# A change to a kernel

A Trainium2 kernel in raw Bass. Each change is traced through the code before it is run; then its result is given, and at the end why.

## The inputs

From the reference program:

~~~python
kernel_name = 'mk_recurrent_d1_jaxref_r8_971093'
_drawn_inputs = setup_inputs
def setup_inputs(seed: int=0):
    np.random.seed(seed)
    _w = jnp.asarray
    def _L0_attn_setup():
        import jax, jax.numpy as jnp
        import numpy as np
        B, C, D, H = (2, 256, 128, 16)
        HE = D // H
        key = jax.random.key(seed)
        k1, k2, k3, k4, k5 = jax.random.split(key, 5)
        s = 0.02
        return {'x': jax.random.normal(k1, (B, C, D), dtype=jnp.float32), 'Wqkv': jax.random.normal(k2, (HE, 3 * HE), dtype=jnp.float32) * s, 'bqkv': jax.random.normal(k3, (3 * HE,), dtype=jnp.float32) * s, 'Wr': jax.random.normal(k4, (D, D), dtype=jnp.float32) * s, 'br': jax.random.normal(k5, (D,), dtype=jnp.float32) * s}
    _L0_attn_in = _L0_attn_setup()
    def _L0_ffn_setup():
        import jax, jax.numpy as jnp
        import numpy as np
        FP8_MAX = 448.0
        key = jax.random.key(seed)
        k_x, k_w, k_b = jax.random.split(key, 3)
        B, S, IN, OUT = (4, 1024, 128, 128)
        x = jax.random.normal(k_x, (B, S, IN), dtype=jnp.float32)
        w_fp32 = jax.random.normal(k_w, (OUT, IN), dtype=jnp.float32)
        weight_fp8 = w_fp32.astype(jnp.float8_e4m3fn).astype(jnp.float32)
        bias = jax.random.normal(k_b, (OUT,), dtype=jnp.float32)
        input_scale = jnp.ones((1,), dtype=jnp.float32)
        weight_scale = jnp.ones((1,), dtype=jnp.float32)
        return {'x': x, 'weight_fp8': weight_fp8, 'bias': bias, 'input_scale': input_scale, 'weight_scale': weight_scale}
    _L0_ffn_in = _L0_ffn_setup()
    _d = {'L0_attn_x': _L0_attn_in['x'], 'L0_attn_Wqkv': _L0_attn_in['Wqkv'], 'L0_attn_bqkv': _L0_attn_in['bqkv'], 'L0_attn_Wr': _L0_attn_in['Wr'], 'L0_attn_br': _L0_attn_in['br'], 'L0_ffn_weight_fp8': _L0_ffn_in['weight_fp8'], 'L0_ffn_bias': _L0_ffn_in['bias'], 'L0_ffn_input_scale': _L0_ffn_in['input_scale'], 'L0_ffn_weight_scale': _L0_ffn_in['weight_scale']}
    _x0 = _d['L0_attn_x']
    _d['L0_attn_x'] = jax.random.normal(jax.random.fold_in(jax.random.key(seed), 1), (4, 1024, 128), dtype=_x0.dtype)
    del _x0
    return _d
def setup_inputs(seed=0):
    import zlib
    import numpy as np
    out = dict(_drawn_inputs(seed))
    spreads = {}
    factors = {'L0_attn_Wqkv': 8.0, 'L0_ffn_bias': 4.136}
    for name, (base, spread) in spreads.items():
        noise = np.random.default_rng([zlib.crc32(name.encode()), seed]).standard_normal(out[name].shape)
        drawn = base * np.exp(spread * noise) if base else spread * noise
        out[name] = jnp.asarray(drawn.astype(out[name].dtype))
    for name, factor in factors.items():
        out[name] = (out[name] * factor).astype(out[name].dtype)
    return out
~~~

## The kernel

This version passes the check below. Parts that the changes do not touch are left out, as marked.

~~~python
from contextlib import ExitStack
import numpy as np
import concourse.bass as bass
from concourse import mybir
F32 = mybir.dt.float32
BF16 = mybir.dt.bfloat16
FP8 = mybir.dt.float8e4
I32 = mybir.dt.int32
ALU = mybir.AluOpType
ACT = mybir.ActivationFunctionType
AX = mybir.AxisListType
P = 128
B, C, D, H = 4, 1024, 128, 16
HE = D // H
TOK = B * C
NBLK = TOK // P
CB = C // P
G = 4
NG = H // G
STEPS = B * NG
PT = 512
PB = PT // P
PIECES = TOK // PT
NP3 = 3
# ... lines 25 to 32 left out
def score_units():
    units = []
    for half in (1, 0):
        blocks, rest = range(half * 4, half * 4 + 4), []
        for i in reversed(blocks):
            nk, first = i % 4, i - i % 4
# ... lines 39 to 51 left out
    for half in (1, 0):
# ... lines 53 to 60 left out
SU = score_units()
AU = attend_units()
# ... lines 63 to 83 left out
PREPARE = (
    {0: ["norm"], 2: ["fill xt"], 3: ["read xt"], 12: ["fill q"], 13: ["read q"], 15: ["fill k"],
     16: ["read k"], 18: ["split"], 20: ["scale"], 22: ["near"], 24: ["far"], 26: ["rescale"]},
    {0: ["fill v"], 1: ["read v"], 12: ["fill vt"], 13: ["read vt"], 16: ["fill suf"], 17: ["read suf"],
     20: ["fill ffn"], 21: ["read ffn"], 23: ["gate"]},
)
FINISH = (
    {17: ["divide"], 21: ["fill ot"], 22: ["read ot"], 25: ["fill y"], 26: ["read y"]},
    {},
)
AT = {"max 0": 0, "fill out 0": 6, "read out 0": 7, "fill rows 0": 9, "read rows 0": 10, "v": 24,
      "fill rows 1": 29, "read rows 1": 30, "fill out 1": 33, "read out 1": 34}
def step_order(parity):
    order = []
    def products(n):
        for back in (1, 0):
            for m in range(NPV):
                due = PV_UNITS[m][-1] + (LAG_MASKED if PV_UNITS[m][-1] in MASKED else LAG)
                if due == n + back * NAU:
                    order.append((-back, "PV", m))
                    if m + 1 in (NPV1, NPV):
                        order.append((-back, "SUMS", PV[m][0]))
    for n in range(NAU):
        order.append((0, "AU", n))
        for s in range(NSU * n // NAU, NSU * (n + 1) // NAU):
            order.append((1, "SU", s))
            if s == HALF1 - 1:
                order.append((1, "MAX", 1))
        products(n)
        if n == AT["max 0"]:
            order.append((0, "MAX", 0))
        for step, what, half in ((0, "rows", 0), (1, "rows", 1), (-1, "out", 0), (0, "out", 1)):
            for kind in ("FILL", "READ"):
                if n == AT[f"{kind.lower()} {what} {half}"]:
                    order.append((step, kind, what, half))
        order += [(0, "PREPARE", stage) for stage in PREPARE[parity].get(n, ())]
        order += [(0, "FINISH", stage) for stage in FINISH[parity].get(n, ())]
        if n == AT["v"]:
            order.append((1, "LOADV"))
        if n == AHALF1:
            order.append((2, "LOAD", 1))
        if n == NAU - 1:
            order.append((2, "LOAD", 0))
    return order
ORDER = [step_order(0), step_order(1)]
assert [e[2:] for e in ORDER[1] if e[1] == "FILL"][-1] == ("out", 1)
# ... lines 130 to 135 stand in the diff
    return not isinstance(count, int) or count >= least
def later_than_loop(p):
    return isinstance(p, int) and p >= PIECES - AHEAD
def events(u):
    for par in range(2):
        for step, what, *of in ORDER[par]:
            if what in ("PREPARE", "FINISH"):
                p = u + (AHEAD if what == "PREPARE" else -AHEAD)
                if not isinstance(u, int) or 0 <= p < PIECES:
                    yield what, p, None, of
            else:
                its = u + (par + step) // 2
                if not isinstance(u, int) or 0 <= its < PAIRS:
                    yield what, its, (par + step) % 2, of
# ... lines 150 to 167 stand in the diff
        yield "PREPARE", p, None, [stage]
    for step, what, *of in ORDER[1]:
        if step == 1:
            yield what, 0, 0, of
            for stage in THIRD.get(of[0], ()) if what == "SU" else ():
                yield "PREPARE", 1, None, [stage]
def events_left():
    for step, what, *of in ORDER[0]:
        if step == -1:
            if what == "FILL":
                for stage in LAST_FINISH[None]:
                    yield "FINISH", PIECES - AHEAD, None, [stage]
            yield what, PAIRS - 1, 1, of
    for stage in FINISH_ALL:
        yield "FINISH", PIECES - 1, None, [stage]
def program(nc, x, wqkv, bqkv, wr, br, wffn, bffn, iscale, wscale, out):
    ctx = ExitStack()
    with ctx:
# ... lines 186 to 193 left out
        split_dram = nc.dram_tensor("split_dram", (2, H, HE, NP3, NP3, TOK), BF16, kind="Internal").ap()
        x_all = sb("x_all", [P, NBLK, D])
        gate = sb("gate", [P, NBLK, D])
        v_all = sb("v_all", [P, NBLK, H, VC])
        num = sb("num", [P, NBLK, H, VC])
        q_op = sb("q_op", [P, 2, G, C], BF16)
        k_op = sb("k_op", [P, 2, G, C], BF16)
        v_op = sb("v_op", [P, 2, CB, G, 32])
        probs = sb("probs", [P, RING, PT])
        diag = sb("diag", [P, 2, 2, G, P])
        ident = sb("ident", [P, P])
        identb = sb("identb", [P, P], BF16)
        wrep = sb("wrep", [P, 3 * HE])
        wbd = sb("wbd", [P, 3, P])
        wbd_half = sb("wbd_half", [P, 3, P])
        bqk = sb("bqk", [P, 2])
        bv = sb("bv", [P, P])
        wr_sb = sb("wr_sb", [P, D])
        br_sb = sb("br_sb", [P, D])
        wf_raw = sb("wf_raw", [P, D])
        wf_dq = sb("wf_dq", [P, D])
        wf_t = sb("wf_t", [P, D])
        bf_sb = sb("bf_sb", [P, D])
        isc = sb("isc", [P, 1])
        risc = sb("risc", [P, 1])
        wsc = sb("wsc", [P, 1])
        stats = sb("stats", [P, NBLK, 6])
# ... lines 221 to 229 left out
        count_i = sb("count_i", [P, CB], I32)
        count = sb("count", [P, CB])
        xn = sb("xn", [P, PB, D])
        xn_t = sb("xn_t", [P, PT])
        qk_f = sb("qk_f", [P, 2, PT])
        qk_r = sb("qk_r", [P, 2, PT])
        qk_p = sb("qk_p", [P, 2, NP3, PT], BF16)
        v_p = sb("v_p", [P, PB, D])
        suf_t = sb("suf_t", [P, PT])
        carry = sb("carry", [P, PIECES + B])
        xs = sb("xs", [P, PT])
        xs_half = sb("xs_half", [P, PT])
        x_fine = sb("x_fine", [P, PT], FP8)
        x_pos = sb("x_pos", [P, PT], FP8)
        x_neg = sb("x_neg", [P, PT], FP8)
        x_far = sb("x_far", [P, PT])
        x_q = sb("x_q", [P, PT])
        x_dq = sb("x_dq", [P, PT])
        z = sb("z", [P, PB, D])
        th = sb("th", [P, PB, D])
        sig = sb("sig", [P, PB, D])
        tops = sb("tops", [P, 2, 4, G, 3])
        top = sb("top", [P, 2, 4, G])
        e0 = sb("e0", [P, 2, 2, 4, G])
        top_r = sb("top_r", [P, 2, 4, G])
        top_p = sb("top_p", [P, 2, 4, NP3, G], BF16)
        top_t = sb("top_t", [NP3 * G, 2, PT], BF16)
        sums_t = sb("sums_t", [P, 2, PT])
        scaled = sb("scaled", [P, 2, 4, G, VC])
        rden = sb("rden", [P, PB, H])
        o_p = sb("o_p", [P, PB, D])
        o_t = sb("o_t", [P, PT])
        y1 = sb("y1", [P, PB, D])
        y2 = sb("y2", [P, PB, D])
        y3 = sb("y3", [P, PB, D])
        st_ps = ps("st_ps", [P, STBANKS, PT])
        s_ps = ps("s_ps", [P, SBANKS, PT])
        pv_ps = ps("pv_ps", [P, PT])
        mix_ps = ps("mix_ps", [P, PT])
        mixb_ps = mix_ps[:, :].bitcast(BF16)
# ... lines 270 to 276 stand in the diff
                v_full v_done v_copied vt_full scanned carry_done suf_full suf_done
                xs_done half_done fine_done pos_done neg_done far_done xq_done xdq_done
                ffn_full z_done th_done sig_done gate_done
                upper_loaded0 upper_loaded1 lower_loaded0 lower_loaded1 s_full diag_copied diag_masked diag_reduced s_reduced
                top_ready e0_ready hi_ready res_ready mid_ready low_ready rows_full rows_copied rows_loaded
                v_op_zero v_op_ready st_full exp_done masked pv_done sums_copied sums_full scaled_done num_done
                den_inverted o_done ot_full ot_copied y_full y1_done y2_done y3_done stored""".split():
            sem(name)
        S = sems
        block = ctx.enter_context(nc.Block())
        def wait_apart(engine, semaphore, value):
            engine.wait_ge(semaphore, value)
            engine.sem_inc(S["waited"], 1)
# ... lines 290 to 293 left out
        def parts(p):
            if isinstance(p, int) and p == 1:
                return probs[:, 0:NP3, :].bitcast(BF16).rearrange("p c (s t) -> p s c t", s=2)
            return qk_p[:, :, :, :]
        def turned(p):
            return probs[:, NP3, :] if isinstance(p, int) and p == 1 else xn_t
# ... lines 300 to 303 left out
        def run(engine, do):
# ... lines 305 to 309 left out
            for u in range(AHEAD):
                pair(u)
            with engine.Fori(AHEAD, PAIRS - AHEAD) as u:
                pair(u)
            for u in range(PAIRS - AHEAD, PAIRS):
# ... lines 315 to 318 left out
        def _(sp):
            x_v = x.rearrange("b (n p) d -> p (b n) d", p=P)
            sp.dma_start(x_all[:, 0:CB, :], x_v[:, 0:CB, :]).then_inc(S["x_loaded0"], 16)
            sp.dma_start(wrep[:, :], wqkv.rearrange("(a e) f -> a e f", a=1).to_broadcast([H, HE, 3 * HE]))\
                .then_inc(S["wrep_loaded"], 16)
# ... lines 324 to 341 stand in the diff
                tok, head = C * step_batch(u) + PT * half, step_head(u, par)
                done = S[f"upper_loaded{par}"] if half else S[f"lower_loaded{par}"]
                for side, op in enumerate((q_op, k_op)):
                    rows = split_dram[side, bass.ds(head, G), :, :, :, bass.ds(tok, PT)]
                    sp.dma_start(op[0:ROWS, par, :, half * PT:(half + 1) * PT],
                                 rows.rearrange("h f a b t -> (f a b) h t")).then_inc(done, 16)
            def load_rows(par, half, t):
                sp.wait_ge(S["rows_copied"], 2 * t + (1 if half else 2))
                sp.dma_start(q_op[MROW:MROW + NP3, par, :, half * PT:(half + 1) * PT], top_t[:, half, :])\
                    .then_inc(S["rows_loaded"], 16)
            out_v = out.rearrange("b (n p) d -> p (b n) d", p=P)
            def store_out(p):
                wait_apart(sp, S["y3_done"], p + 1)
                sp.dma_start(out_v[:, bass.ds(piece_block(p), PB), :], y3[:, :, :]).then_inc(S["stored"], 16)
# ... lines 356 to 374 stand in the diff
        def _(act):
# ... lines 376 to 390 stand in the diff
                act.activation(std[:, blocks], vareps[:, blocks], ACT.Sqrt).then_inc(S["sqrt_done"], 1)
            def prepare(stage, p):
                if stage == "read xt":
                    act.wait_ge(S["xt_full"], p + 1)
                    if later(p, AHEAD):
                        act.wait_ge(S["v_full"], p)
                        act.wait_ge(S["scanned"], p)
                        act.wait_ge(S["xs_done"], p)
                    act.activation(turned(p)[:, :], small_bank("xt", p)[:, :], ACT.Copy).then_inc(S["xt_copied"], 1)
                elif stage in ("read q", "read k"):
# ... lines 401 to 409 stand in the diff
                                   v_p[:, :, :].rearrange("p n (h e) -> p n h e", e=HE), ACT.Copy)\
                        .then_inc(S["v_copied"], 1)
                elif stage == "read suf":
                    act.wait_ge(S["suf_full"], p + 1)
                    act.activation(num[:, bass.ds(piece_block(p), PB), :, 0:HE],
                                   mix_ps[:, :].rearrange("p (n h e) -> p n h e", n=PB, e=HE), ACT.Copy)\
                        .then_inc(S["suf_done"], 1)
                elif stage == "read ffn":
                    act.wait_ge(S["z_done"], p + 1)
                    if later(p):
                        act.wait_ge(S["sig_done"], p)
                    act.activation(th[:, :, :], z[:, :, :], ACT.Tanh, scale=0.5).then_inc(S["th_done"], 1)
            def diag_copy(n, t):
                k = sum(v[0] for v in SU[:n])
                act.wait_ge(S["s_full"], NSU * t + n + 1)
                if k >= 4 or later(t):
                    act.wait_ge(S["diag_reduced"], 4 * t + k // 2 - 1)
                act.activation(diag[:, k // 2 % 2, k % 2, :, :],
                               s_ps[:, n % SBANKS, :].rearrange("p (h k) -> p h k", h=G), ACT.Copy)\
                    .then_inc(S["diag_copied"], 1)
            def weights0(half, par, t):
                act.wait_ge(S["top_ready"], 2 * t + (1 if half else 2))
                act.activation(e0[:, par, half, :, :], top[:, half, :, :], ACT.Exp, scale=-SCALE)\
                    .then_inc(S["e0_ready"], 1)
            def rows_copy(half, t):
                act.wait_ge(S["rows_full"], 2 * t + (1 if half else 2))
                if later(t):
                    act.wait_ge(S["rows_loaded"], 16 * (2 * t - (1 if half else 0)))
                act.activation(top_t[:, half, :], mixb_ps[0:NP3 * G, 0:PT], ACT.Copy)\
                    .then_inc(S["rows_copied"], 1)
            def exps(n, t):
                half, kb, heads, q0, nq = AU[n]
                act.wait_ge(S["st_full"], NAU * t + n + 1)
                m, back = slot_before(n, RING, NAU)
                if later(t, back):
                    act.wait_ge(S["pv_done"], NPV * (t - back) + PV_OF[m] + 1)
                w = len(heads) * nq
                act.activation(probs[:, n % RING, 0:w], st_ps[:, n % STBANKS, 0:w], ACT.Exp, scale=SCALE)\
                    .then_inc(S["exp_done"], 1)
            def copy_sums(half, t):
                act.wait_ge(S["pv_done"], NPV * t + (NPV1 if half else NPV))
                if later(t):
                    act.wait_ge(S["sums_full"], 2 * t - (1 if half else 0))
                act.activation(sums_t[:, half, :], pv_ps[:, :], ACT.Copy).then_inc(S["sums_copied"], 1)
            def finish(stage, p):
                if stage == "read ot":
                    act.wait_ge(S["ot_full"], p + 1)
                    act.activation(o_t[:, :], mix_ps[:, :], ACT.Copy).then_inc(S["ot_copied"], 1)
            def do(what, u, par, of):
# ... lines 459 to 464 left out
                elif what == "READ" and of[0] == "rows":
                    rows_copy(of[1], 2 * u + par)
                elif what == "SUMS":
# ... lines 468 to 474 stand in the diff
                    prepare(of[0], u)
# ... lines 476 to 482 stand in the diff
            pe.wait_ge(S["pool_const"], 3)
            pe.wait_ge(S["wbd_ready"], 6)
            def quarters(product, done, bank=mix_ps):
# ... lines 486 to 490 left out
            def fill(kind, n, t=None):
                if kind == "xt":
                    pe.wait_ge(S["xn_ready"], PB * n + PB)
                    quarters(lambda to, i: pe.transpose(to, xn[:, i, :], ident[:, :]), "xt_full",
                             small_bank(kind, n))
                    return S["xt_copied"], n + 1
                if kind in ("q", "k"):
                    side = int(kind == "k")
                    pe.wait_ge(S["xt_copied"], n + 1)
                    pe.matmul(small_bank(kind, n)[:, :], wbd[:, side, :], turned(n)[:, :], start=True, stop=True)\
                        .then_inc(S["qk_full"], 1)
                    return S["qk_float"], 2 * n + side + 1
                if kind == "v":
                    quarters(times(wbd[:, 2, :], turned(n)), "v_full")
# ... lines 505 to 513 left out
                if kind == "ffn":
                    pe.wait_ge(S["xdq_done"], n + 1)
                    quarters(times(wf_t[:, :], x_dq), "ffn_full")
                    return S["z_done"], n + 1
                if kind == "ot":
                    pe.wait_ge(S["o_done"], n + 1)
                    quarters(lambda to, i: pe.transpose(to, o_p[:, i, :], ident[:, :]), "ot_full")
# ... lines 521 to 526 stand in the diff
                    half = n
                    pe.wait_ge(S["low_ready"], 2 * t + (1 if half else 2))
                    for i in range(4):
                        mm = pe.transpose(mixb_ps[0:NP3 * G, P * i:P * (i + 1)], top_p[:, half, i, :, :],
# ... lines 531 to 537 left out
            def scores(n, u, par):
                t = 2 * u + par
                is_diag, i, heads, k0, nk = SU[n]
# ... lines 541 to 545 left out
                if later(t, back):
# ... lines 547 to 552 left out
                for c, h in enumerate(heads):
                    mm = pe.matmul(s_ps[:, n % SBANKS, c * w:(c + 1) * w], q_op[0:MROW, par, h, P * i:P * (i + 1)],
                                   k_op[0:MROW, par, h, P * k0:P * (k0 + nk)], start=True, stop=True)
                mm.then_inc(S["s_full"], 1)
            def attend(n, u, par):
                t = 2 * u + par
                half, kb, heads, q0, nq = AU[n]
                m, back = slot_before(n, STBANKS, NAU)
                if later(t, back):
# ... lines 562 to 564 left out
                for c, h in enumerate(heads):
                    mm = pe.matmul(st_ps[:, n % STBANKS, c * nq:(c + 1) * nq],
                                   k_op[:, par, h, P * kb:P * (kb + 1)], q_op[:, par, h, q0:q0 + nq],
                                   start=True, stop=True)
                mm.then_inc(S["st_full"], 1)
            def values(m, u, par):
# ... lines 571 to 577 left out
                if kb == 0 and not (half and not later(t)):
                    pe.wait_ge(S["sums_copied"], 2 * t + (0 if half else 1))
                for n in PV_UNITS[m]:
                    _, _, heads, q0, nq = AU[n]
                    for c, h in enumerate(heads):
                        mm = pe.matmul(pv_ps[32 * h:32 * (h + 1), q0 - half * PT:q0 - half * PT + nq],
# ... lines 584 to 586 left out
            read = [None]
            def refill(kind, n, t=None):
                if isinstance(n, int) and small_bank(kind, n) is pv_ps:
                    if kind == "k" and n == 0:
                        pe.wait_ge(S["xt_copied"], 2)
                    elif kind == "k":
                        pe.wait_ge(S["qk_float"], 2)
                    fill(kind, n, t)
                    return
                if read[0]:
                    pe.wait_ge(*read[0])
                read[0] = fill(kind, n, t)
            def do(what, u, par, of):
                if what == "AU":
                    if of[0] == 0 and par == 0 and later(u):
                        read[0] = (S["num_done"], 4 * u - 1)
# ... lines 603 to 607 left out
                elif what == "FILL":
                    refill(of[0], of[1], 2 * u + par)
                elif what in ("PREPARE", "FINISH") and of[0].startswith("fill"):
                    refill(of[0].split()[1], u)
                elif what == "SETUP" and of[0] == "weights":
                    pe.wait_ge(*read[0])
                    pe.wait_ge(S["wf_scaled"], 1)
                    pe.transpose(mix_ps[:, 0:P], wf_dq[:, :], ident[:, :]).then_inc(S["wf_full"], 1)
                    read[0] = S["wf_ready"], 1
# ... lines 617 to 632 stand in the diff
                dve.tensor_tensor(dev[:, b], stats[:, b, 1], stats[:, b, 4], ALU.subtract)\
                    .then_inc(S["mean_done"], 1)
                dve.tensor_tensor(m2[:, b], stats[:, b, 2], stats[:, b, 5], ALU.add).then_inc(S["mean_done"], 1)
                dve.wait_ge(S["mean_done"], 6 * c + 3)
                dve.tensor_scalar(mean[:, b], mean2[:, b], 0.5, None, ALU.mult).then_inc(S["mean_done"], 1)
                dve.tensor_tensor(dev2[:, b], dev[:, b], dev[:, b], ALU.mult).then_inc(S["mean_done"], 1)
                dve.wait_ge(S["mean_done"], 6 * c + 5)
                dve.scalar_tensor_tensor(out=var[:, b], in0=dev2[:, b], scalar=D / 4.0, in1=m2[:, b],
                                         op0=ALU.mult, op1=ALU.add).then_inc(S["mean_done"], 1)
                dve.wait_ge(S["mean_done"], 6 * c + 6)
                dve.tensor_scalar(vareps[:, b], var[:, b], 1.0 / D, EPS, ALU.mult, ALU.add)\
                    .then_inc(S["norm_ready"], 1)
# ... lines 645 to 650 stand in the diff
                dve.wait_ge(S["pool_const"], 4)
                dve.tensor_copy(count[:, :], count_i[:, :]).then_inc(S["weights_used"], 1)
                dve.wait_ge(S["weights_used"], 2)
                for b in range(B):
                    dve.tensor_copy(num[:, CB * b:CB * (b + 1), :, HE],
                                    count[:, :].rearrange("p (n a) -> p n a", a=1).to_broadcast([P, CB, H]))\
                        .then_inc(S["setup_dve"], 1)
            def prepare(stage, p):
                if stage == "norm":
                    blk = piece_block(p)
                    dve.wait_ge(S["rstd_ready"], 2 if later(p, AHEAD) else 1)
                    if later(p):
                        dve.wait_ge(S["xt_full"], p)
                    for i in range(PB):
                        dve.tensor_scalar(xn[:, i, :], x_all[:, bass.ds(blk + i, 1), :],
                                          mean[:, bass.ds(blk + i, 1)], rstd[:, bass.ds(blk + i, 1)],
                                          ALU.subtract, ALU.mult).then_inc(S["xn_ready"], 1)
# ... lines 668 to 678 stand in the diff
                                          ALU.subtract).then_inc(S["qk_mid"], 1)
                        if later(p):
                            dve.wait_ge(S["qk_low"], n - 2)
                        dve.tensor_tensor(qk_r[:, side, :], qk_f[:, side, :], parts(p)[:, side, 0, :],
                                          ALU.subtract).then_inc(S["qk_res"], 1)
                elif stage == "read v":
                    dve.wait_ge(S["v_full"], p + 1)
                    if later(p):
                        dve.wait_ge(S["v_copied"], p)
                    dve.tensor_tensor(v_p[:, :, :], mix_ps[:, :].rearrange("p (n d) -> p n d", n=PB),
                                      bv[:, :].rearrange("p (a d) -> p a d", a=1).to_broadcast([P, PB, D]), ALU.add)\
                        .then_inc(S["v_done"], 1)
                elif stage == "read vt":
                    dve.wait_ge(S["vt_full"], p + 1)
                    if later(p):
# ... lines 694 to 696 left out
                        dve.wait_ge(S["setup_dve"], 3 + B)
                    dve.tensor_tensor_scan(suf_t[:, ::-1], mix_ps[:, ::-1], turned(p)[:, :],
                                           carry[:, bass.ds(piece_carry(p), 1)], ALU.add, ALU.bypass)\
                        .then_inc(S["scanned"], 1)
# ... lines 701 to 721 stand in the diff
                                      saturate=False).then_inc(S["neg_done"], 1)
                elif stage == "far":
                    wait_apart(dve, S["neg_done"], p + 1)
                    wait_apart(dve, S["pos_done"], p + 1)
                    dve.tensor_tensor(x_far[:, :], x_pos[:, :], x_neg[:, :], ALU.add).then_inc(S["far_done"], 1)
                    wait_apart(dve, S["far_done"], p + 1)
# ... lines 728 to 738 stand in the diff
                        dve.wait_ge(S["gate_done"], p)
                    dve.tensor_tensor(z[:, :, :], mix_ps[:, :].rearrange("p (n d) -> p n d", n=PB),
                                      bf_sb[:, :].rearrange("p (a d) -> p a d", a=1).to_broadcast([P, PB, D]),
                                      ALU.add).then_inc(S["z_done"], 1)
                elif stage == "gate":
                    dve.wait_ge(S["th_done"], p + 1)
                    dve.tensor_scalar(sig[:, :, :], th[:, :, :], 0.5, 0.5, ALU.mult, ALU.add)\
                        .then_inc(S["sig_done"], 1)
            def finish(stage, p):
                if stage == "divide":
                    dve.wait_ge(S["num_done"], 4 * (p + AHEAD) if not later_than_loop(p) else 2 * STEPS - (PIECES - 1 - p))
                    if later(p):
                        dve.wait_ge(S["o_done"], p)
                    dve.reciprocal(rden[:, :, :], num[:, bass.ds(piece_block(p), PB), :, HE])\
# ... lines 753 to 758 stand in the diff
                                      br_sb[:, :].rearrange("p (a d) -> p a d", a=1).to_broadcast([P, PB, D]),
                                      ALU.add).then_inc(S["y1_done"], 1)
            def reduce(n, t):
                is_diag, i, heads, k0, nk = SU[n]
# ... lines 763 to 768 left out
                dve.tensor_reduce(tops[:, half, i % 4, heads[0]:heads[-1] + 1, slot],
                                  s_ps[:, n % SBANKS, 0:len(heads) * nk * P].rearrange("p (h k) -> p h k", h=len(heads)),
# ... lines 771 to 777 left out
            def maxima(half, t):
# ... lines 779 to 781 left out
                if later(t):
# ... lines 783 to 787 left out
                dve.tensor_scalar(top_p[:, half, :, 0, :], top[:, half, :, :], -1.0, None, ALU.mult)\
                    .then_inc(S["hi_ready"], 1)
                dve.wait_ge(S["hi_ready"], n)
                dve.scalar_tensor_tensor(out=top_r[:, half, :, :], in0=top[:, half, :, :], scalar=-1.0,
                                         in1=top_p[:, half, :, 0, :], op0=ALU.mult, op1=ALU.subtract)\
# ... lines 793 to 798 left out
            def gather(half, u, par):
                t = 2 * u + par
                n = 2 * t + (1 if half else 2)
                mine = num[:, bass.ds(CB * step_batch(u) + 4 * half, 4), bass.ds(step_head(u, par), G), :]
                dve.wait_ge(S["e0_ready"], n)
                dve.wait_ge(S["suf_done"], pieces_for(u))
                if later(t):
                    dve.wait_ge(S["num_done"], n - 2)
                dve.tensor_tensor(scaled[:, half, :, :, :], mine,
                                  e0[:, par, half, :, :].rearrange("p i (h a) -> p i h a", a=1)
                                  .to_broadcast([P, 4, G, VC]), ALU.mult).then_inc(S["scaled_done"], 1)
                dve.wait_ge(S["sums_full"], n)
                dve.wait_ge(S["scaled_done"], n)
                dve.tensor_tensor(mine, scaled[:, half, :, :, :],
                                  mix_ps[:, :].rearrange("p (i h c) -> p i h c", i=4, h=G)[:, :, :, 0:VC],
                                  ALU.add).then_inc(S["num_done"], 1)
            def do(what, u, par, of):
                if what == "SU":
                    reduce(of[0], 2 * u + par)
                    if of[0] in DIAG_AFTER:
                        reduce_diag(DIAG_AFTER[of[0]], 2 * u + par)
                elif what == "MAX":
# ... lines 821 to 836 stand in the diff
            pool.memset(ident[:, :], 0.0).then_inc(S["pool_const"], 1)
            pool.wait_ge(S["pool_const"], 1)
            pool.affine_select(out=ident[:, :], in_=ident[:, :], compare_op=ALU.not_equal, fill=1.0, base=0,
                               pattern=[[-1, P]], channel_multiplier=1).then_inc(S["pool_const"], 1)
            pool.wait_ge(S["pool_const"], 2)
            pool.tensor_copy(identb[:, :], ident[:, :]).then_inc(S["pool_const"], 1)
            pool.iota(count_i[:, :], pattern=[[-P, CB]], base=C, channel_multiplier=-1)\
                .then_inc(S["pool_const"], 1)
            pool.wait_ge(S["wrep_loaded"], 16)
            for m in range(3):
                src = wrep[:, HE * m:HE * (m + 1)].rearrange("p (a f) -> p a f", a=1).to_broadcast([P, H, HE])
                pool.affine_select(out=wbd_half[:, m, :].rearrange("p (h f) -> p h f", h=H), in_=src,
                                   compare_op=ALU.is_ge, fill=0.0, base=0, pattern=[[-HE, H], [0, HE]],
                                   channel_multiplier=1).then_inc(S["wbd_ready"], 1)
            pool.wait_ge(S["wbd_ready"], 3)
            for m in range(3):
                pool.affine_select(out=wbd[:, m, :].rearrange("p (h f) -> p h f", h=H),
                                   in_=wbd_half[:, m, :].rearrange("p (h f) -> p h f", h=H),
                                   compare_op=ALU.is_ge, fill=0.0, base=HE - 1,
                                   pattern=[[HE, H], [0, HE]], channel_multiplier=-1).then_inc(S["wbd_ready"], 1)
            pool.wait_ge(S["wbd_ready"], 6)
            pool.memset(q_op[64:128, :, :, :].bitcast(F32), 0.0).then_inc(S["rows_set"], 1)
            pool.wait_ge(S["rows_set"], 2)
            pool.memset(k_op[MROW:MROW + NP3, :, :, :].bitcast(F32), TWO_ONES).then_inc(S["rows_set"], 1)
            pool.wait_ge(S["rows_set"], 3)
            pool.wait_ge(S["wbd_ready"], 6)
            def prepare(stage, p):
                if stage in ("read q", "read k"):
                    side = int(stage == "read k")
                    n = 2 * p + side + 1
                    if not later(p, AHEAD):
                        pool.wait_ge(S["qk_mid"], n)
                        pool.wait_ge(S["qk_res"], n)
                        pool.tensor_tensor(parts(p)[:, side, 2, :], qk_r[:, side, :], parts(p)[:, side, 1, :],
                                           ALU.subtract).then_inc(S["qk_low"], 1)
                        return
                    pool.wait_ge(S["qk_float"], n)
                    pool.wait_ge(S["qk_hi"], n)
                    pool.tensor_tensor(qk_p[:, side, 1, :], qk_f[:, side, :], qk_p[:, side, 0, :], ALU.subtract)\
                        .then_inc(S["qk_mid"], 1)
                    if later(p):
                        pool.wait_ge(S["qk_low"], n - 2)
                    pool.tensor_tensor(qk_r[:, side, :], qk_f[:, side, :], qk_p[:, side, 0, :], ALU.subtract)\
                        .then_inc(S["qk_res"], 1)
                    pool.wait_ge(S["qk_mid"], n)
                    pool.wait_ge(S["qk_res"], n)
# ... lines 883 to 888 left out
            def finish(stage, p):
                if stage == "divide":
# ... lines 891 to 894 left out
                    pool.tensor_tensor(o_p[:, :, :].rearrange("p n (h e) -> p n h e", e=HE), mine[:, :, :, 0:HE],
                                       rden[:, :, :].rearrange("p n (h a) -> p n h a", a=1)
                                       .to_broadcast([P, PB, H, HE]), ALU.mult).then_inc(S["o_done"], 1)
# ... lines 898 to 916 left out
            def load_v(u, par):
# ... lines 918 to 924 left out
                pool.wait_ge(S["v_copied"], pieces_for(u))
# ... lines 926 to 928 left out
            def mask_exps(n, t):
                half, kb, heads, q0, nq = AU[n]
# ... lines 931 to 949 left out
def kernel(**inputs):
# ... lines 951 to 954 left out
    for name in _INS:
        a = np.ascontiguousarray(inputs[name])
        arrays[name] = a
        args.append(nc.dram_tensor(name, a.shape, mybir.dt.from_np(a.dtype), kind="ExternalInput").ap())
    args.append(nc.dram_tensor("out", (B, C, D), F32, kind="ExternalOutput").ap())
# ... lines 960 to 962 left out
~~~

## The check

Each version is built for the chip and then run in the instruction-level simulator with its race detector on. The run must end, and the outputs must be finite and agree with the reference within bounds. A version can fail by a data race, a semaphore race, a deadlock, NaN or inf, wrong values, a read of memory that it has not written, or a refusal by the build. The simulator fills memory that was never written with NaN and refuses most reads of bytes that still belong to an earlier tile.

## Change 1, to the kernel above

~~~diff
--- before.py
+++ after.py
@@ -130,6 +130,7 @@
 FINISH_ALL = [stage for part in FINISH for n in sorted(part) for stage in part[n]]
 PAIRS = STEPS // 2
 AHEAD = PIECES // B
+SPLIT = 16 * 2 * NP3
 def pieces_for(u):
     return min(u + AHEAD, PIECES) if isinstance(u, int) else u + AHEAD
 def later(count, least=1):
@@ -150,18 +151,20 @@
             if isinstance(u, int) and u == PAIRS - 1 and par == 1 and what == "AU":
                 for stage in LAST_FINISH.get(of[0], ()):
                     yield "FINISH", PIECES - AHEAD, None, [stage]
-FIRST = [("norm", 0), ("norm", 1), ("fill xt", 0), ("read xt", 0), ("fill xt", 1), ("read xt", 1)]
+FIRST = [("PREPARE", "norm", 0), ("SETUP", "measure", 1), ("PREPARE", "fill xt", 0), ("PREPARE", "read xt", 0),
+         ("PREPARE", "norm", 1), ("PREPARE", "fill xt", 1), ("PREPARE", "read xt", 1), ("SETUP", "measure", 2),
+         ("SETUP", "measure", 3)]
 for _p in range(AHEAD):
     for _side in "qk":
-        FIRST += [(f"fill {_side}", _p), (f"read {_side}", _p)]
-    FIRST.append(("split", _p))
+        FIRST += [("PREPARE", f"fill {_side}", _p), ("PREPARE", f"read {_side}", _p)]
+    FIRST.append(("PREPARE", "split", _p))
 SECOND = [("fill v", 0), ("read v", 0), ("scale", 0), ("near", 0), ("fill vt", 0), ("read vt", 0), ("far", 0),
           ("rescale", 0), ("fill suf", 0), ("read suf", 0), ("fill ffn", 0), ("read ffn", 0), ("gate", 0)]
 THIRD = {1: ["fill v"], 2: ["read v"], 4: ["scale"], 6: ["near"], 8: ["fill vt"], 9: ["read vt"], 11: ["far"],
          13: ["rescale"], 15: ["fill suf"], 16: ["read suf"], 18: ["fill ffn"], 19: ["read ffn"], 21: ["gate"]}
 def events_ahead():
-    for stage, p in FIRST:
-        yield "PREPARE", p, None, [stage]
+    for what, stage, p in FIRST:
+        yield what, p, None, [stage]
     yield "SETUP", 1, None, ["statistics"]
     yield "SETUP", 0, None, ["weights"]
     for stage, p in SECOND:
@@ -270,7 +273,7 @@
         def small_bank(kind, p):
             ahead = isinstance(p, int) and p < AHEAD
             return pv_ps if ahead and (kind == "k" or (kind == "xt" and p == 1)) else mix_ps
-        for name in """waited x_loaded0 x_loaded1 x_loaded2 x_loaded3 weights_loaded wrep_loaded
+        for name in """waited x_loaded0 x_loaded1 x_loaded2 x_loaded3 biases_loaded weights_loaded wr_loaded wrep_loaded
                 stats_done mean_done norm_ready sqrt_done setup_dve
                 pool_const rows_set wbd_ready wf_scaled wf_full wf_ready
                 rstd_ready weights_used xn_ready xt_full xt_copied qk_full qk_hi qk_float qk_res qk_mid qk_low split_stored
@@ -324,18 +327,29 @@
             for b in range(1, B):
                 sp.dma_start(x_all[:, CB * b:CB * (b + 1), :], x_v[:, CB * b:CB * (b + 1), :])\
                     .then_inc(S[f"x_loaded{b}"], 16)
-            def store_split(p):
+            def store_split(p, heads=slice(0, H)):
                 tok = P * piece_block(p)
+                lanes = slice(HE * heads.start, HE * heads.stop)
                 for side in range(2):
                     wait_apart(sp, S["qk_low"], 2 * p + side + 1)
                     for c in range(NP3):
-                        rows = split_dram[0, :, :, :, c, bass.ds(tok, PT)] if side == 0 else \
-                            split_dram[1, :, :, c, :, bass.ds(tok, PT)]
-                        sp.dma_start(rows.rearrange("h f c t -> (h f) c t"), parts(p)[:, side, :, :])\
+                        rows = split_dram[0, heads, :, :, c, bass.ds(tok, PT)] if side == 0 else \
+                            split_dram[1, heads, :, c, :, bass.ds(tok, PT)]
+                        sp.dma_start(rows.rearrange("h f c t -> (h f) c t"), parts(p)[lanes, side, :, :])\
                             .then_inc(S["split_stored"], 16)
+            def first_operands():
+                for p in range(AHEAD):
+                    store_split(p, slice(0, G))
+                    sp.wait_ge(S["split_stored"], SPLIT * (p + 1))
+                    load_operands(1 - p, 0, 0)
+                for p in range(AHEAD):
+                    store_split(p, slice(G, H))
+                sp.wait_ge(S["split_stored"], SPLIT * 2 * AHEAD)
+                for half in (1, 0):
+                    load_operands(half, 0, 1)
             def load_operands(half, u, par):
-                wait_apart(sp, S["split_stored"], 16 * 2 * NP3 * (pieces_for(u) if later(u) or par or not half else 1))
                 if later(u):
+                    wait_apart(sp, S["split_stored"], SPLIT * (AHEAD + pieces_for(u)))
                     t = 2 * (u - 1) + par
                     wait_apart(sp, S["st_full"], NAU * t + (AHALF1 if half else NAU))
                     wait_apart(sp, S["s_full"], NSU * (t + 1))
@@ -356,19 +370,14 @@
             def do(what, u, par, of):
                 if what == "READ" and of[0] == "rows":
                     load_rows(par, of[1], 2 * u + par)
-                elif what == "PREPARE" and of[0] == "split":
+                elif what == "PREPARE" and of[0] == "split" and later(u, AHEAD):
                     store_split(u)
-                    if isinstance(u, int) and u == 0:
-                        load_operands(1, 0, 0)
-                    elif isinstance(u, int) and u == 1:
-                        load_operands(0, 0, 0)
-                        load_operands(1, 0, 1)
-                        load_operands(0, 0, 1)
                 elif what == "FINISH" and of[0] == "read y":
                     store_out(u)
                 elif what == "LOAD":
                     load_operands(of[0], u, par)
             sp.wait_ge(S["rows_set"], 3)
+            first_operands()
             run(sp, do)
             sp.wait_ge(S["stored"], 16 * PIECES)
         @block.scalar
@@ -376,15 +385,8 @@
             for dst, src in (
                 (bqk[:, 0:1], bqkv[0:HE].rearrange("(a e f) -> a e f", a=1, f=1).to_broadcast([H, HE, 1])),
                 (bqk[:, 1:2], bqkv[HE:2 * HE].rearrange("(a e f) -> a e f", a=1, f=1).to_broadcast([H, HE, 1])),
-                (bv[:, :], bqkv[2 * HE:].rearrange("(a b e) -> a b e", a=1, b=1).to_broadcast([P, H, HE])),
-                (wr_sb[:, :], wr),
-                (br_sb[:, :], br.rearrange("(a d) -> a d", a=1).to_broadcast([P, D])),
-                (wf_raw[:, :], wffn),
-                (bf_sb[:, :], bffn.rearrange("(a d) -> a d", a=1).to_broadcast([P, D])),
-                (isc[:, :], iscale.rearrange("(a d) -> a d", a=1).to_broadcast([P, 1])),
-                (wsc[:, :], wscale.rearrange("(a d) -> a d", a=1).to_broadcast([P, 1])),
             ):
-                act.dma_start(dst, src).then_inc(S["weights_loaded"], 16)
+                act.dma_start(dst, src).then_inc(S["biases_loaded"], 16)
             def statistics(c):
                 act.wait_ge(S["norm_ready"], c + 1)
                 blocks = slice(0, CB) if c == 0 else slice(CB, NBLK)
@@ -401,9 +403,26 @@
                     side = int(stage == "read k")
                     act.wait_ge(S["qk_full"], 2 * p + side + 1)
                     if later(p, AHEAD):
-                        act.wait_ge(S["split_stored"], 16 * 2 * NP3 * p)
+                        act.wait_ge(S["split_stored"], SPLIT * (AHEAD + p))
                     act.activation(parts(p)[:, side, 0, :], small_bank("qk"[side], p)[:, :], ACT.Identity,
                                    bias=bqk[:, side:side + 1]).then_inc(S["qk_hi"], 1)
+                    if later(p):
+                        act.wait_ge(S["qk_res"], 2 * p + side - 1)
+                    act.activation(qk_f[:, side, :], small_bank("qk"[side], p)[:, :], ACT.Identity,
+                                   bias=bqk[:, side:side + 1]).then_inc(S["qk_float"], 1)
+                elif stage == "scale":
+                    if later(p):
+                        act.wait_ge(S["fine_done"], p)
+                        act.wait_ge(S["neg_done"], p)
+                    act.activation(xs[:, :], turned(p)[:, :], ACT.Copy, scale=risc[:, 0:1])\
+                        .then_inc(S["xs_done"], 1)
+                    act.wait_ge(S["xs_done"], p + 1)
+                    act.activation(xs_half[:, :], xs[:, :], ACT.Copy, scale=0.5).then_inc(S["half_done"], 1)
+                elif stage == "rescale":
+                    act.wait_ge(S["xq_done"], p + 1)
+                    if later(p):
+                        act.wait_ge(S["ffn_full"], p)
+                    act.activation(x_dq[:, :], x_q[:, :], ACT.Copy, scale=isc[:, 0:1]).then_inc(S["xdq_done"], 1)
                 elif stage == "read v":
                     act.wait_ge(S["v_done"], p + 1)
                     act.activation(v_all[:, bass.ds(piece_block(p), PB), :, 0:HE],
@@ -468,7 +487,8 @@
                     copy_sums(of[0], 2 * u + par)
                 elif what == "SETUP" and of[0] == "statistics":
                     statistics(u)
-                elif what == "SETUP":
+                elif what == "SETUP" and of[0] == "weights":
+                    act.wait_ge(S["weights_used"], 2)
                     act.wait_ge(S["wf_full"], 1)
                     act.activation(wf_t[:, :], mix_ps[:, 0:P], ACT.Copy).then_inc(S["wf_ready"], 1)
                 elif what == "PREPARE":
@@ -476,7 +496,17 @@
                 elif what == "FINISH":
                     finish(of[0], u)
             statistics(0)
-            act.wait_ge(S["weights_loaded"], 144)
+            for dst, src in (
+                (bv[:, :], bqkv[2 * HE:].rearrange("(a b e) -> a b e", a=1, b=1).to_broadcast([P, H, HE])),
+                (wf_raw[:, :], wffn),
+                (wsc[:, :], wscale.rearrange("(a d) -> a d", a=1).to_broadcast([P, 1])),
+                (isc[:, :], iscale.rearrange("(a d) -> a d", a=1).to_broadcast([P, 1])),
+                (bf_sb[:, :], bffn.rearrange("(a d) -> a d", a=1).to_broadcast([P, D])),
+            ):
+                act.dma_start(dst, src).then_inc(S["weights_loaded"], 16)
+            for dst, src in ((wr_sb[:, :], wr), (br_sb[:, :], br.rearrange("(a d) -> a d", a=1).to_broadcast([P, D]))):
+                act.dma_start(dst, src).then_inc(S["wr_loaded"], 16)
+            act.wait_ge(S["biases_loaded"], 32)
             run(act, do)
         @block.tensor
         def _(pe):
@@ -521,6 +551,8 @@
                     return S["ot_copied"], n + 1
                 if kind == "y":
                     pe.wait_ge(S["ot_copied"], n + 1)
+                    if not later(n):
+                        pe.wait_ge(S["wr_loaded"], 32)
                     quarters(times(wr_sb[:, :], o_t), "y_full")
                     return S["y1_done"], n + 1
                 if kind == "rows":
@@ -617,16 +649,15 @@
             run(pe, do)
         @block.vector
         def _(dve):
-            dve.memset(k_op[64:128, :, :, :].bitcast(F32), 0.0).then_inc(S["rows_set"], 1)
             dve.memset(v_all[:, :, :, HE:VC], 1.0).then_inc(S["setup_dve"], 1)
             dve.memset(carry[:, :], 0.0).then_inc(S["setup_dve"], 1)
             dve.memset(tops[:, :, :, :, :], 0.0).then_inc(S["setup_dve"], 1)
+            def measure(b):
+                dve.wait_ge(S[f"x_loaded{b}"], 16)
+                for n in range(CB * b, CB * (b + 1)):
+                    dve.bn_stats(stats[:, n, :], x_all[:, n, :]).then_inc(S["stats_done"], 1)
             def statistics(c):
                 first, end = (0, CB) if c == 0 else (CB, NBLK)
-                for n in range(first, end):
-                    if n % CB == 0:
-                        dve.wait_ge(S[f"x_loaded{n // CB}"], 16)
-                    dve.bn_stats(stats[:, n, :], x_all[:, n, :]).then_inc(S["stats_done"], 1)
                 dve.wait_ge(S["stats_done"], end)
                 b = slice(first, end)
                 dve.tensor_tensor(mean2[:, b], stats[:, b, 1], stats[:, b, 4], ALU.add).then_inc(S["mean_done"], 1)
@@ -645,6 +676,7 @@
                 dve.wait_ge(S["sqrt_done"], c + 1)
                 dve.reciprocal(rstd[:, b], std[:, b]).then_inc(S["rstd_ready"], 1)
             def weights():
+                dve.wait_ge(S["weights_loaded"], 80)
                 dve.tensor_scalar(wf_dq[:, :], wf_raw[:, :], wsc[:, 0:1], None, ALU.mult)\
                     .then_inc(S["wf_scaled"], 1)
                 dve.reciprocal(risc[:, :], isc[:, :]).then_inc(S["weights_used"], 1)
@@ -668,11 +700,6 @@
                 elif stage in ("read q", "read k"):
                     side = int(stage == "read k")
                     n = 2 * p + side + 1
-                    if later(p):
-                        dve.wait_ge(S["qk_res"], n - 2)
-                    dve.wait_ge(S["qk_hi"], 2 * p + side + 1)
-                    dve.tensor_scalar(qk_f[:, side, :], small_bank("qk"[side], p)[:, :], bqk[:, side:side + 1], None, ALU.add)\
-                        .then_inc(S["qk_float"], 1)
                     if not later(p, AHEAD):
                         dve.wait_ge(S["qk_float"], n)
                         dve.tensor_tensor(parts(p)[:, side, 1, :], qk_f[:, side, :], parts(p)[:, side, 0, :],
@@ -701,21 +728,13 @@
                     dve.wait_ge(S["scanned"], p + 1)
                     dve.tensor_copy(carry[:, bass.ds(piece_carry(p) + 1, 1)],
                                     suf_t[:, 0:1]).then_inc(S["carry_done"], 1)
-                elif stage == "scale":
-                    dve.wait_ge(S["xt_copied"], p + 1)
-                    if later(p):
-                        dve.wait_ge(S["fine_done"], p)
-                        dve.wait_ge(S["half_done"], p)
-                    dve.tensor_scalar(xs[:, :], turned(p)[:, :], risc[:, 0:1], None, ALU.mult).then_inc(S["xs_done"], 1)
-                    dve.wait_ge(S["xs_done"], p + 1)
-                    dve.tensor_scalar(xs_half[:, :], xs[:, :], 0.5, None, ALU.mult).then_inc(S["half_done"], 1)
                 elif stage == "near":
+                    wait_apart(dve, S["half_done"], p + 1)
                     if later(p):
                         wait_apart(dve, S["far_done"], p)
                         wait_apart(dve, S["xq_done"], p)
                     dve.tensor_scalar(x_fine[:, :], xs[:, :], FINE, -FINE, ALU.min, ALU.max, saturate=False)\
                         .then_inc(S["fine_done"], 1)
-                    wait_apart(dve, S["half_done"], p + 1)
                     dve.tensor_scalar(x_pos[:, :], xs_half[:, :], FINE / 2, FP8_MAX / 2, ALU.max, ALU.min,
                                       saturate=False).then_inc(S["pos_done"], 1)
                     dve.tensor_scalar(x_neg[:, :], xs_half[:, :], -FINE / 2, -FP8_MAX / 2, ALU.min, ALU.max,
@@ -728,11 +747,6 @@
                     wait_apart(dve, S["fine_done"], p + 1)
                     dve.scalar_tensor_tensor(out=x_q[:, :], in0=x_far[:, :], scalar=2.0, in1=x_fine[:, :],
                                              op0=ALU.mult, op1=ALU.add).then_inc(S["xq_done"], 1)
-                elif stage == "rescale":
-                    dve.wait_ge(S["xq_done"], p + 1)
-                    if later(p):
-                        dve.wait_ge(S["ffn_full"], p)
-                    dve.tensor_scalar(x_dq[:, :], x_q[:, :], isc[:, 0:1], None, ALU.mult).then_inc(S["xdq_done"], 1)
                 elif stage == "read ffn":
                     dve.wait_ge(S["ffn_full"], p + 1)
                     if later(p):
@@ -753,6 +767,8 @@
                         .then_inc(S["den_inverted"], 1)
                 elif stage == "read y":
                     dve.wait_ge(S["y_full"], p + 1)
+                    if not later(p):
+                        dve.wait_ge(S["wr_loaded"], 32)
                     if later(p):
                         dve.wait_ge(S["y2_done"], p)
                     dve.tensor_tensor(y1[:, :, :], mix_ps[:, :].rearrange("p (n d) -> p n d", n=PB),
@@ -821,16 +837,20 @@
                     maxima(of[0], 2 * u + par)
                 elif what == "READ" and of[0] == "out":
                     gather(of[1], u, par)
+                elif what == "SETUP" and of[0] == "measure":
+                    measure(u)
+                    if u == 1:
+                        dve.memset(k_op[64:128, :, :, :].bitcast(F32), 0.0).then_inc(S["rows_set"], 1)
                 elif what == "SETUP" and of[0] == "statistics":
                     statistics(u)
-                elif what == "SETUP":
+                elif what == "SETUP" and of[0] == "weights":
                     weights()
                 elif what == "PREPARE":
                     prepare(of[0], u)
                 elif what == "FINISH":
                     finish(of[0], u)
+            measure(0)
             statistics(0)
-            dve.wait_ge(S["weights_loaded"], 144)
             run(dve, do)
         @block.gpsimd
         def _(pool):
~~~

### Trace

1. Hunks in order.
   - Constants: `SPLIT = 16*2*NP3`, with `AHEAD = PIECES // B`.
   - `FIRST` becomes (what, stage, p) triples with `measure` entries; `events_ahead` yields `what`.
   - Semaphores `biases_loaded` and `wr_loaded` are added.
   - SP: `store_split` takes a head range, `first_operands` is new, the `split_stored` thresholds change, and splits below AHEAD leave `do`.
   - ACT: bias DMAs count on `biases_loaded`. The other loads move after `statistics(0)` and count on `weights_loaded` (5) and `wr_loaded` (2). ACT takes over `qk_f`, `xs`, `xs_half` and `x_dq`.
   - PE: `y` gains a conditional `wr_loaded` wait.
   - DVE: the `k_op` memset moves into `measure(1)`, `weights` waits 80, "read q/k", "scale" and "rescale" shrink, "read y" gains a conditional `wr_loaded` wait, and the 144 wait goes.

2. Do the `split_stored` counts agree? SPLIT = 96 and AHEAD = 8 // 4 = 2. One `store_split` issues 2 sides × 3 DMAs × 16 = 96. Piece 0, heads 0 to 3: 96, waited with `SPLIT * (p + 1)`. Piece 1: 192. The two stores of heads 4 to 15 give 384 = `SPLIT * 2 * AHEAD`. Piece 2 then gives 480, and `load_operands` at u = 1 waits 96 × (2 + 3) = 480. At u = 6, `pieces_for` is 8, so 960 = 384 + 6 × 96. Every wait equals the full total of what SP has issued by then or earlier, so no partial DMA count satisfies one early. ACT at p = 2 waits 96 × 4 = 384, when both early pieces are fully stored.

3. Lanes: `slice(0, G)` gives partitions 0:32 and `slice(G, H)` gives 32:128, matching h·HE. The early load reads G heads at `step_head(0, 0)`; that helper is left out. If it is 0, the later stores touch disjoint DRAM.

4. Can `exps` overwrite `probs[:, 0:NP3]`, the home of `parts(1)`, while heads 4 to 15 are still being stored? Operands for step 0 now arrive at 192, before 384. However, `attend` reads all partitions of `q_op`, including MROW rows written by `load_rows`. Those are issued by SP after `first_operands`, whose wait at 384 precedes them. The attend waits at 562 to 564 are left out. If they include `rows_loaded`, as a read of those rows requires, the store precedes the exponentials. The printed lines show no failure.

5. Is there a cycle in the startup? `rows_set` needs three increments: the Pool memset, the DVE memset in `measure(1)`, and Pool's ones. DVE reaches it after norm 0 and `x_loaded1`, and SP queues that load before waiting on `rows_set`. DVE norm 1 waits `xt_full` 1, which PE gives after xn of piece 0. ACT for q of piece 1 waits `qk_res` 1, already passed by DVE in q of piece 0. No cycle appears.

6. Statistics: `measure(0)` gives 8, and `statistics(0)` waits `stats_done` 8. Measures 1, 2 and 3 in `FIRST` bring 32 before `statistics(1)`. The ACT and PE `SETUP` branches name "weights", so they skip `measure`; Pool's `do` is left out.

7. q and k on ACT. The `qk_f` overwrite waits `qk_res` 2p + side − 1, the previous piece's same side; the mid reads of pieces 2 and up are covered through `split_stored` and `qk_low`. DVE for p < 2 now waits `qk_float` but not `qk_hi` before reading `parts(p)[:, side, 0, :]`. Both are ACT instructions, hi first. The Trainium skill's PSUM page calls the ACT queue strict FIFO and says updates attached to an instruction fire on its completion, which points to hi finishing before float. It does not state outright that a later completion covers an earlier write, so some doubt remains.

8. "scale" on ACT reads `turned(p)`, which ACT itself wrote. The wait on `xt_copied` is gone, but "read q" waited `qk_full`, and PE issued that product after waiting `xt_copied`. `risc` and `isc` come through `weights_used` 2 and DVE's wait of 80 = 5 × 16. `near` waits `half_done`; ACT waited `xs_done` before producing it, so `xs` is covered. `xs` and `xs_half` are rewritten after `fine_done` and `neg_done`. The next write of `x_q` comes after DVE's "read ffn", whose `ffn_full` follows `xdq_done`. The chain holds. A [P, 1] pointer scale is legal for ACTIVATE.

9. `wr_sb` and `br_sb`. Writers: two ACT DMAs, counting 32 on `wr_loaded`. Readers: PE in `quarters(times(wr_sb[:, :], o_t), "y_full")` and DVE in "read y" with `br_sb`. Waits: `if not later(n): pe.wait_ge(S["wr_loaded"], 32)` and the same form on DVE. When is `later(p)` false? It returns `not isinstance(count, int) or count >= least`, so it is false only for a Python integer 0.

10. With what p does FINISH reach these lines? `events(u)` sets `p = u - AHEAD`. `run` unrolls u = 0 and 1: p = −2 and −1, both dropped by `0 <= p < PIECES`. Then `engine.Fori(AHEAD, PAIRS - AHEAD) as u` runs u = 2 to 5 with a runtime u. There p is an expression whose run-time values are 0, 1, 2, 3, and `isinstance` is false, so `later` is True. The unrolled tail has u = 6 and 7, so p = 4 and 5. `LAST_FINISH` and `FINISH_ALL` give p = 6 and 7. No call ever has the integer 0, so neither `wr_loaded` wait is emitted on either engine.

11. Does anything else order those loads? The removed `dve.wait_ge(S["weights_loaded"], 144)` and ACT's own 144 covered them. The new 80 counts five other DMAs, and `biases_loaded` counts the two bias loads. No printed line other than the two dead waits mentions `wr_loaded`, and `finish` on ACT has none. The DMA page says two DMAs through one engine are not ordered and that only the full completion count proves data landed. So PE's first `y` product reads `wr_sb` and DVE's add reads `br_sb` with no ordering after their DMA writes, however early the data lands in practice.

12. Weighing: the missing `wr_loaded` wait is certain on every schedule and is a race between a DMA write and engine reads of SBUF. The bytes have very likely landed by the third pair, so values would be right and no NaN is expected; the detector is what should object. The `qk_hi` reliance in step 7 is only possible, and would be a fault of the same class. Forecast: a data race, on `wr_sb` or `br_sb`.

Verdict before the run: it fails with a data race (chance of passing: 6 in 100).

### Result

The version failed with a data race.

~~~text
RaceCondition: Single-core race (core 0)
READ(wr_sb) without proper synchronization with prior op WRITE(wr_sb) that updates wr_loaded to 16, but this READ only waited on wr_loaded >= 0. The prior op is SDMA packets on HWDGE queue of Activation (qActDynamicHW) engines 0,1,2,3,4,5,6,7,8,9,10,11,12,13,14,15 (#7 on engine 0).
Prior Instruction I-499 : ACT DMACopy out=[dt.float32@wr_sb_set:[[128, 128], [1, 128]]] in=[dt.float32@L0_attn_Wr_set:[[128, 128], [1, 128]]] queue=qActDynamicHW mode=Copy oob_is_err=True cce_op=AluOpType.bypass single_packet=False ant_dge_precooked=True  update:S[wr_loaded]+=16
Current Instruction I-4315 :  PE Matmult wait:S[ot_copied]>=R[PE_tmp_3960] out=[dt.float32@mix_ps_set:[[512, 128], [1, 128]]] in=[dt.float32@wr_sb_set:[[128, 128], [1, 128]], dt.float32@o_t_set:[[512, 128], [1, 128]]] start_tensor_calc=True stop_tensor_calc=True tile_size=(128, 128) tile_position=(0, 0) 
~~~

## Trying a fix

Steps 9 to 11 found this fault. I-499 is ACT's load of `wr_sb`, updating `wr_loaded` to 16; I-4315 is PE's `y` product, waiting only on `ot_copied`. Both `wr_loaded` waits must be emitted for a runtime piece too, on PE and equally on DVE for `br_sb`.

~~~diff
--- before.py
+++ after.py
@@ -552,6 +552,5 @@
                 if kind == "y":
                     pe.wait_ge(S["ot_copied"], n + 1)
-                    if not later(n):
-                        pe.wait_ge(S["wr_loaded"], 32)
+                    pe.wait_ge(S["wr_loaded"], 32)
                     quarters(times(wr_sb[:, :], o_t), "y_full")
                     return S["y1_done"], n + 1
@@ -768,6 +767,5 @@
                 elif stage == "read y":
                     dve.wait_ge(S["y_full"], p + 1)
-                    if not later(p):
-                        dve.wait_ge(S["wr_loaded"], 32)
+                    dve.wait_ge(S["wr_loaded"], 32)
                     if later(p):
                         dve.wait_ge(S["y2_done"], p)
~~~

Each reader now waits for 32, the full total of the two loads, before its first use. Nothing lowers `wr_loaded` on a printed line, so the repeated constant waits pass afterwards, and the loads wait on no result of `y`, so no cycle arises. The `qk_hi` reliance of step 7 lies in the startup, which most likely ran before the reported read. The remaining risk is a later race hidden by this stop, in the loop or its tail. Chance of passing: 87 in 100.

The patched version passed the check.

The run confirms that waits for 32 emitted in every `y` and "read y" stage close the race; the patched version was not run on a chip. The try was wrong that DVE's wait must be emitted too. PE now waits for 32, which counts the load of `br_sb` as well, before the product that raises `y_full`, and DVE waits for `y_full` before it reads `br_sb`. By the code, PE's wait alone therefore orders both reads; no run tested that hunk alone. The patch cures the fault and keeps the deferred loads. PE's waits after the first are redundant as well; by the code, one wait in PE's "weights" branch could replace them all, but it would stand earlier.

## Why change 1 failed

`later` is false only for a Python integer below 1, and no `y` or "read y" stage that is built has such a piece number: the first ones lie inside `Fori`, where p is a runtime value. A first-pass guard there emits nothing. Before the change, the two waits for 144 on ACT and DVE covered these loads.

On a chip the order is equally absent: the Trainium skill's DMA page says only the full completion count shows that data has landed. The load is issued far ahead of the read, so stale weights are unlikely there; not run.

The trace in hindsight. The forecast was right, and steps 9 to 11 decided it. The message names `wr_sb` on PE; the `br_sb` half on DVE is not named and rests on the same guard.

Step 9 is too narrow in one point: `later(p)` is false for −2 and −1 as well as for 0. Step 10 drops those two values, so the conclusion stands. Step 11 overstates one point: the semaphore list and the two loads also mention `wr_loaded`. What holds is that no printed line other than the two dead waits waits on it. Step 4 rested on the left-out attend waits and step 3 on `step_head`. Step 7's doubt, DVE no longer waiting for `qk_hi` before it reads the first pieces, stands unchanged in the patched version, so the check accepts it; for a chip that settles nothing.

To carry over. When a change moves a load onto its own semaphore and guards the reader's wait by a first-pass test, list the values the index really takes at build time: a piece whose number is a runtime value never looks like integer 0.
